# A change to a kernel

A Trainium2 kernel in Tile for eight cores. Each change is traced through the code before it is run; then its result is given, and at the end why.

## The inputs

From the reference program:

~~~python
kernel_name = 'mk_adaln_d1_jaxref_r4_0a29e5'
_drawn_inputs = setup_float32
def setup_float32(seed: int=0):
    np.random.seed(seed)
    _w = jnp.asarray
    def _L0_attn_setup():
        import jax, jax.numpy as jnp
        import numpy as np
        B, C, L = (64, 128, 1024)
        key = jax.random.key(0)
        x = jax.random.normal(key, (B, C, L), dtype=jnp.float32)
        return {'x': x}
    _L0_attn_in = _L0_attn_setup()
    def _L0_ffn_setup():
        import jax, jax.numpy as jnp
        import numpy as np
        D_MODEL = 1024
        D_FF = 2752
        key = jax.random.key(0)
        k1, k2, k3, k4 = jax.random.split(key, 4)
        x = jax.random.normal(k1, (2, 512, D_MODEL), dtype=jnp.float32)
        W_gate = jax.random.normal(k2, (D_FF, D_MODEL), dtype=jnp.float32) * D_MODEL ** (-0.5)
        W_up = jax.random.normal(k3, (D_FF, D_MODEL), dtype=jnp.float32) * D_MODEL ** (-0.5)
        W_down = jax.random.normal(k4, (D_MODEL, D_FF), dtype=jnp.float32) * D_FF ** (-0.5)
        return {'x': x, 'W_gate': W_gate, 'W_up': W_up, 'W_down': W_down}
    _L0_ffn_in = _L0_ffn_setup()
    _L0_c = _w((lambda *s: np.random.randn(*s).astype(np.float32) * 0.05)(2, 1024))
    _L0_wmod = _w((lambda *s: np.random.randn(*s).astype(np.float32) * 0.05)(1024, 6 * 1024) * 1024 ** (-0.5))
    _d = {'L0_attn_x': _L0_attn_in['x'], 'L0_ffn_W_gate': _L0_ffn_in['W_gate'], 'L0_ffn_W_up': _L0_ffn_in['W_up'], 'L0_ffn_W_down': _L0_ffn_in['W_down'], 'L0_c': _L0_c, 'L0_wmod': _L0_wmod}
    _x0 = _d['L0_attn_x']
    _d['L0_attn_x'] = jax.random.normal(jax.random.fold_in(jax.random.key(0), 1), (2, 2048, 1024), dtype=_x0.dtype)
    del _x0
    return _d
def setup_float32(seed=0):
    import zlib
    import numpy as np
    out = dict(_drawn_inputs(seed))
    spreads = {}
    factors = {}
    for name, (base, spread) in spreads.items():
        noise = np.random.default_rng([zlib.crc32(name.encode()), seed]).standard_normal(out[name].shape)
        drawn = base * np.exp(spread * noise) if base else spread * noise
        out[name] = jnp.asarray(drawn.astype(out[name].dtype))
    for name, factor in factors.items():
        out[name] = (out[name] * factor).astype(out[name].dtype)
    return out
def setup_inputs():
    return {k: jnp.asarray(v).astype(jnp.bfloat16) for k, v in setup_float32(0).items()}
~~~

## The kernel

This version passes the check below.

~~~python
import numpy as np
import concourse.bass as bass
import concourse.tile as tile
from concourse import mybir
from concourse.masks import make_identity
from concourse.replica_groups import get_cc_xor_peer_info
ALL = ("core_a", "core_b", "hbm")
BF = mybir.dt.bfloat16
F32 = mybir.dt.float32
ACTF = mybir.ActivationFunctionType
ALU = mybir.AluOpType
GROUPS = [list(range(8))]
NB = 8
NJ = 21
LEFT = 64
CHUNKS = [[0, 1], [2, 3, 4], [5, 6, 7, 8, 9], [10, 11, 12, 13, 14], [15, 16, 17, 18, 19, 20, 21]]
WDCH = [list(range(0, 11)), list(range(11, 22))]
def input_shard_spec():
    return {
        "L0_attn_x": (None, ALL, None),
        "L0_ffn_W_gate": (None, ALL),
        "L0_ffn_W_up": (None, ALL),
        "L0_ffn_W_down": (ALL, None),
    }
def kernel(tc, ins, outs):
    nc = tc.nc
    x_d = ins["L0_attn_x"]
    wg_d = ins["L0_ffn_W_gate"]
    wu_d = ins["L0_ffn_W_up"]
    wd_d = ins["L0_ffn_W_down"]
    c_d = ins["L0_c"]
    wm_d = ins["L0_wmod"]
    out = outs[0]
    sel_d = nc.inline_tensor(np.kron(np.eye(2), np.tile(np.eye(5), (8, 1))).astype(np.float32), name="sel_tab")
    hl_d = nc.inline_tensor(np.kron(np.eye(8), np.tile(np.eye(2), (2, 1))).astype(np.float32), name="hl_tab")
    big = tc.tile_pool(name="big", bufs=1)
    per = tc.tile_pool(name="per", bufs=1)
    wrk = tc.tile_pool(name="wrk", bufs=3)
    with big as big, per as per, wrk as wrk, tc.tile_pool(name="drp", bufs=1, space=bass.MemoryType.DRAM) as drp:
        A0 = 0
        B0 = 45056
        C0 = B0 + 47104
        D0 = C0 + 22528
        E0 = D0 + 5120
        F0 = E0 + 8192
        H20 = F0 + 11008
        X10 = H20 + 8192
        XK0 = X10 + 8192
        def tl(pool, shape, dt, name, **k):
            return pool.tile(shape, dt, name=name, **k)
        ch_cols = [sum(256 if j < NJ else 128 for j in ch) for ch in CHUNKS]
        ch_off = [A0, A0 + 8192, A0 + 20480, B0, B0 + 20480]
        st_off = [0, 1024, 2560, 5120, 7680]
        V, SC, GP, PE = nc.vector, nc.scalar, nc.gpsimd, nc.tensor
        SC.preload_act_table_set("natural_log_exp_and_others")
        c_sb = tl(per, [16, 128], BF, "c_sb")
        SC.dma_start(c_sb[:], c_d[:, :].rearrange("b (k p) -> (b k) p", p=128))
        sel = tl(per, [80, 10], F32, "sel")
        hl = tl(per, [32, 16], F32, "hl")
        selb = tl(per, [80, 10], BF, "selb")
        SC.dma_start(sel[:], sel_d[:, :])
        SC.dma_start(hl[:], hl_d[:, :])
        pid = nc.sync.partition_id()
        xs = tl(big, [128, 4, 1024], BF, "xs", offset=B0)
        for i in (0, 2, 1, 3):
            nc.sync.dma_start(xs[:, i, :], x_d[i // 2, (i % 2) * 128:(i % 2 + 1) * 128, :])
        wm = [tl(big, [128, 8, 384], BF, f"wm{h}", offset=B0 + 8192 + 6144 * h) for h in range(2)]
        def load_wm(h):
            for u in range(2):
                nc.sync.dma_start(
                    wm[h][:, 4 * u:4 * u + 4, :],
                    wm_d[512 * u:512 * (u + 1), bass.ds(pid * 384 + 3072 * h, 384)].rearrange("(k p) c -> p k c", p=128))
        NE = 5
        wgu_e = [tl(big, [128, NE * 128], BF, f"w_e{u}", offset=D0 + 2560 * u) for u in range(2)]
        LN = NJ - 2 * NE
        LR = NJ - NE
        w_c1 = [tl(big, [128, NE * 4, 32], BF, f"w_c1{u}", offset=B0 + 20480 + 1280 * u) for u in range(2)]
        w_lt = [tl(big, [128, LN * 4, 32], BF, f"w_lt{u}", offset=B0 + 23040 + 2816 * u) for u in range(2)]
        w_lf = [tl(big, [128, 2, 32], BF, f"w_lf{u}", offset=B0 + 28672 + 128 * u) for u in range(2)]
        wd_e = tl(big, [128, 4, NE * 32], BF, "wd_e", offset=C0 + 12288)
        wd_r = tl(big, [128, 4, LR * 32], BF, "wd_r", offset=C0 + 12288 + 1280)
        wd_lf = tl(big, [128, 4, 32], BF, "wd_lf", offset=C0 + 12288 + 5376)
        def load_early(j0, j1):
            for w_sb, w_d in zip(wgu_e, (wg_d, wu_d)):
                v = w_d[0:NE * 128, :].rearrange("(p j) d -> p j d", j=NE)
                nc.sync.dma_start(w_sb[:, j0 * 128:j1 * 128].rearrange("p (j d) -> p j d", d=128), v[:, j0:j1, :])
        def load_squares(w_sb, w_d, j0, j1):
            v = w_d[NE * 128:NJ * 128, :].rearrange("(h r) d -> h r d", h=32)
            for i in range(4):
                nc.sync.dma_start(w_sb[32 * i:32 * i + 32], v[:, 4 * (j0 - NE):4 * (j1 - NE), 32 * i:32 * i + 32])
        def load_late():
            for w_sb, w_d in zip(w_c1, (wg_d, wu_d)):
                load_squares(w_sb, w_d, NE, 2 * NE)
            for w_sb, w_f, w_d in zip(w_lt, w_lf, (wg_d, wu_d)):
                load_squares(w_sb, w_d, 2 * NE, NJ)
                v = w_d[NJ * 128:2752, :].rearrange("(n h) d -> h n d", h=32)
                for i in range(4):
                    nc.sync.dma_start(w_f[32 * i:32 * i + 32], v[:, :, 32 * i:32 * i + 32])
            for i in range(4):
                for w_sb, o, n in ((wd_e, 0, NE * 32), (wd_r, NE * 128, LR * 32)):
                    nc.sync.dma_start(w_sb[32 * i:32 * i + 32], wd_d[:, o + n * i:o + n * (i + 1)].rearrange("(q a) f -> a q f", a=32))
            for i in range(4):
                nc.sync.dma_start(wd_lf[32 * i:32 * i + 32],
                                  wd_d[:, 2688 + 32 * (i % 2):2720 + 32 * (i % 2)].rearrange("(q a) f -> a q f", a=32))
        load_wm(0)
        load_early(0, NE)
        load_wm(1)
        ident = tl(per, [128, 128], BF, "ident")
        make_identity(nc, ident[:])
        oh = tl(per, [128, 64], BF, "oh")
        V.memset(oh[:], 0.0)
        V.memset(oh[:, 31:32], 1.0)
        ones = tl(per, [128, 128], BF, "ones")
        V.memset(ones[:], 1.0 / 1024.0)
        cst = tl(per, [128, 4, 128], BF, "cst")
        V.memset(cst[:], 0.0)
        for g in range(4):
            V.memset(cst[32 * g:32 * g + 32, g, :], 1.0 / 32.0)
        idf = tl(per, [128, 128], F32, "idf")
        make_identity(nc, idf[:])
        cse = tl(per, [128, 4, 128], BF, "cse")
        GP.memset(cse[:], 0.0)
        msk = tl(per, [128, 2], F32, "msk")
        for g in range(4):
            q = slice(32 * g, 32 * g + 32)
            GP.tensor_copy(cse[q, g, :].rearrange("p (r c) -> p r c", c=32),
                           ident[q, 32 * g:32 * g + 32].rearrange("p (r c) -> p r c", r=1).to_broadcast([32, 4, 32]))
            GP.tensor_scalar(msk[q, 0:1], ident[q, 32 * g + g // 2:32 * g + g // 2 + 1], -1.0, None, op0=ALU.mult)
            GP.tensor_copy(msk[q, 1:2], ident[q, 32 * g + 2 + g // 2:32 * g + 3 + g // 2])
        epst = tl(per, [128, 1], F32, "epst")
        V.memset(epst[:], 1e-5)
        stage = [tl(big, [128, ch_cols[i]], BF, f"stage{i}", offset=F0 + st_off[i]) for i in range(5)]
        stage_d = [tl(per, [128, 11, 128], BF, f"stage_d{i}") for i in range(2)]
        x1T = tl(big, [128, NB, 512], BF, "x1T", offset=X10)
        h2 = tl(big, [128, NB, 512], BF, "h2", offset=H20)
        strow = tl(big, [128, 2, 256], BF, "strow", offset=B0 + 36864)
        K1 = tl(per, [128, 3, 8], F32, "K1")
        K2 = tl(per, [128, 3, 8], F32, "K2")
        K3 = tl(per, [128, 3, 8], F32, "K3")
        K4 = tl(per, [128, 3, 8], F32, "K4")
        AS = tl(per, [128, 8, 32], BF, "AS")
        GP.memset(AS[:], 0.0)
        GP.memset(K2[:, 2, :], 0.0)
        GP.memset(K3[:, 0, :], 0.0)
        def first_chunk(i, alloc):
            pt = alloc([128, 1024], BF, "ptw")
            for n, (j, u) in enumerate((j, u) for j in CHUNKS[i] for u in range(2)):
                PE.transpose(pt[:, 128 * n:128 * n + 128], wgu_e[u][:, j * 128:(j + 1) * 128], ident[:])
            return lambda ev, a, b: ev(stage[i][:, a:b], pt[:, a:b])
        def turn_w(i, part=None):
            js = [j for j in CHUNKS[i] if j < NJ]
            src = w_c1 if i == 2 else w_lt
            o = js[0] - (NE if i == 2 else 2 * NE)
            dst = stage[i][:, 0:len(js) * 256].rearrange("p (j u h n) -> p j u n h", u=2, n=4, h=32)
            for n in range(*(part or (0, 2 * len(js)))):
                u, q = n // len(js), n % len(js)
                V.transpose(dst[:, q, u], src[u][:, 4 * (o + q):4 * (o + q) + 4, :])
            if len(js) < len(CHUNKS[i]):
                for u in range(2):
                    V.transpose(stage[i][:, len(js) * 256 + 64 * u:len(js) * 256 + 64 * u + 64],
                                w_lf[u][:].rearrange("p n d -> p (n d)"))
        def turn_wd(js):
            for j in js:
                if j < NE:
                    V.transpose(stage_d[j // 11][:, j % 11, :], wd_e[:].rearrange("p q (h j) -> p j q h", j=NE)[:, j])
                elif j < NJ:
                    V.transpose(stage_d[j // 11][:, j % 11, :],
                                wd_r[:].rearrange("p q (h j n) -> p j q h n", h=8, n=4)[:, j - NE])
                else:
                    V.transpose(stage_d[j // 11][:, j % 11, :], wd_lf[:].rearrange("p q h -> p (q h)"))
        wgu = [None] * 5
        def send_chunk(i):
            wgu[i] = tl(big, [128, 8, ch_cols[i]], BF, f"wgu{i}", offset=ch_off[i])
            with tc.collective(replica_groups=GROUPS, shared_outs=[wgu[i][:]], sems=1, stream=f"w{i % 2}") as cc:
                inc = cc.remote_dma_broadcast_einops(wgu[i][:], stage[i][:], remote_sem=cc.sems[0], repeat="R p f -> S p R f")
                cc.wait_inc(cc.sems[0], inc, acquire=[wgu[i][:]])
        psA = tc.tile_pool(name="psA", bufs=1, space=bass.MemoryType.PSUM)
        ET = mybir.EngineType
        sched = tc.manual_schedule(engines={ET.PE, ET.DVE, ET.Activation, ET.Pool})
        sched.__enter__()
        with psA as ps:
            def trt(shape, dt, name):
                return tl(ps, shape, dt, name, tag="tr", bufs=2)
            def rowt(name):
                return tl(ps, [128, 512], F32, name, tag="row", bufs=2)
            def xbt(name, shape=(128, 512), dt=F32):
                return tl(ps, list(shape), dt, name, tag="xb", bufs=4)
            G0 = tl(per, [32, 384], F32, "modG0")
            open0 = tc.collective(replica_groups=GROUPS, shared_outs=[G0[:]], sems=1, stream="mod0")
            cc0 = open0.__enter__()
            z = tl(big, [128, 4, 1024], BF, "z", offset=B0 + 20480)
            mv = tl(per, [128, 4, 2], F32, "mv")
            rs = tl(per, [128, 4], F32, "rs")
            junk = tl(big, [128, 1024], BF, "junk", offset=C0 + 20480)
            nm = tl(per, [128, 2], F32, "nm")
            qaa = tl(big, [128, 2, 1024], BF, "qaa", offset=C0)
            qab = tl(big, [128, 2, 1024], BF, "qab", offset=C0 + 4096)
            qbb = tl(big, [128, 2, 1024], BF, "qbb", offset=C0 + 8192)
            st = [tl(per, [128, 2, 6], F32, f"st{i}") for i in range(4)]
            def bn(i, h):
                V.bn_stats(st[i][:, h, :], xs[:, i, 512 * h:512 * (h + 1)])
            def aggr(i):
                V.bn_aggr(mv[:, i, :], st[i][:].rearrange("p a b -> p (a b)"))
            def rstd(i, sc=1.0):
                SC.activation(rs[:, i:i + 1], mv[:, i, 1:2], ACTF.Ln, bias=epst[:], scale=sc)
                SC.activation(rs[:, i:i + 1], rs[:, i:i + 1], ACTF.Exp, scale=-0.5)
            def zap(i):
                V.tensor_scalar(z[:, i, :], xs[:, i, :], mv[:, i, 0:1], rs[:, i:i + 1], op0=ALU.subtract, op1=ALU.mult)
            sp = xbt("sp")
            seen = [0]
            def tsum(q, t, src):
                for g in range(4):
                    PE.matmul(sp[32 * g:32 * g + 32, 0:256], oh[:, 31 - q:63 - q], src[:, t, 256 * g:256 * (g + 1)],
                              start=(seen[0] == 0), stop=(seen[0] == 9), tile_position=(0, 32 * g), skip_group_check=True)
                seen[0] += 1
            cT = tl(per, [128, 16], F32, "cT")
            th = tl(per, [128, 16], F32, "th")
            scT = tl(per, [128, 2, 16], BF, "scT")
            ps_c = trt([128, 16], BF, "ps_c")
            PE.transpose(ps_c[:], c_sb[:], ident[0:16, 0:16])
            bn(0, 0)
            bn(0, 1)
            aggr(0)
            SC.activation(junk[:], xs[:, 2, :], ACTF.Copy, accum_out=nm[:, 0:1])
            rstd(0)
            SC.activation(th[:], ps_c[:], ACTF.Exp, scale=-1.0)
            bn(1, 0)
            V.tensor_scalar(nm[:, 1:2], nm[:, 0:1], -1.0 / 1024.0, None, op0=ALU.mult)
            V.tensor_scalar(mv[:, 2, 0:1], nm[:, 0:1], 1.0 / 1024.0, None, op0=ALU.mult)
            SC.activation(junk[:], xs[:, 2, :], ACTF.Square, bias=nm[:, 1:2], accum_out=mv[:, 2, 1:2])
            bn(1, 1)
            aggr(1)
            V.tensor_copy(cT[:], ps_c[:])
            GP.tensor_scalar(th[:], th[:], 1.0, None, op0=ALU.add)
            zap(0)
            V.reciprocal(th[:], th[:])
            GP.tensor_tensor(th[:], th[:], cT[:], op=ALU.mult)
            GP.tensor_copy(scT[:, 0, :], th[:])
            GP.tensor_tensor(scT[:, 1, :], th[:], scT[:, 0, :], op=ALU.subtract)
            rstd(2, 1.0 / 1024.0)
            rstd(1)
            bn(3, 0)
            zap(2)
            GP.tensor_tensor(qbb[:, 0, :], z[:, 2, :], z[:, 2, :], op=ALU.mult)
            bn(3, 1)
            aggr(3)
            zap(1)
            SC.activation(qaa[:, 0, :], z[:, 0, :], ACTF.Square)
            rstd(3)
            V.tensor_tensor(qab[:, 0, :], z[:, 0, :], z[:, 2, :], op=ALU.mult)
            zap(3)
            V.tensor_tensor(qab[:, 1, :], z[:, 1, :], z[:, 3, :], op=ALU.mult)
            SA, CA, GA = range(3)
            scv = scT[:].rearrange("p u (b k) -> p (u b) k", k=8)
            def mod_rows(h, copy):
                pm = rowt(f"pm{h}")
                for k in range(8):
                    for g in range(4):
                        PE.matmul(pm[32 * g:32 * g + 4, 0:96], scv[:, :, k], wm[h][:, k, 96 * g:96 * (g + 1)], start=(k == 0), stop=(k == 7),
                                  tile_position=(0, 32 * g), skip_group_check=True)
                row = tl(per, [4, 384], (F32, BF)[h], f"modrow{h}")
                parts = [lambda g=g, copy=copy: (copy or V.tensor_copy)(row[:, 96 * g:96 * g + 96], pm[32 * g:32 * g + 4, 0:96]) for g in range(4)]
                if copy is None:
                    return row, parts
                for f in parts:
                    f()
                return row
            def mod_send(h, row):
                if h == 0:
                    inc = cc0.remote_dma_broadcast_einops(G0[:], row[:], remote_sem=cc0.sems[0], repeat="R b f -> S (R b) f")
                    cc0.wait_inc(cc0.sems[0], inc, acquire=[G0[:]])
                    open0.__exit__(None, None, None)
                    return G0
                G = tl(per, [32, 384], BF, f"modG{h}")
                with tc.collective(replica_groups=GROUPS, shared_outs=[G[:]], sems=1, stream=f"mod{h}") as cc:
                    inc = cc.remote_dma_broadcast_einops(G[:], row[:], remote_sem=cc.sems[0], repeat="R b f -> S (R b) f")
                    cc.wait_inc(cc.sems[0], inc, acquire=[G[:]])
                return G
            hlb = tl(per, [32, 16], BF, "hlb")
            def mod_mm(h, G, alloc):
                pc = alloc(f"pc{h}")[:, 0:48].rearrange("p (j c) -> p j c", j=3)
                for j in range(3):
                    PE.matmul(pc[:, j, :], G[:, j * 128:(j + 1) * 128], (hl, hlb)[h][:], start=True, stop=True)
                return pc
            def mod_take(h, pc):
                m = tl(per, [128, 2, 3, 8], F32, f"mod{h}")
                for b in range(2):
                    V.tensor_copy(
                        m[:, b].rearrange("p c k -> p (c k)").rearrange("p (r j) -> p r j", j=3),
                        pc.rearrange("p j (r b) -> p b r j", b=2)[:, b])
                return m
            za, zb = z[:, 0:2, :], z[:, 2:4, :]
            ptz = {}
            def z_tr(blk, alloc=None):
                pt = trt([128, 2, 512], BF, "ptz") if alloc is None else alloc("ptz", [128, 2, 512], BF)
                for u in range(2):
                    for i in range(4):
                        PE.transpose(pt[:, u, i * 128:(i + 1) * 128], z[:, i, (blk + u) * 128:(blk + u + 1) * 128], ident[:])
                ptz[blk] = pt
            warm = trt([128, 512], F32, "warm")
            for _ in range(44):
                PE.matmul(warm[:, 0:128], ident[:], ident[:], start=True, stop=True)
            QAA, QAB, QBB, QZA, QZB = range(5)
            tsum(QZA, 0, za)
            tsum(QZB, 0, zb)
            mod_send(0, mod_rows(0, SC.copy))
            SC.activation(qaa[:, 1, :], z[:, 1, :], ACTF.Square)
            V.tensor_tensor(qbb[:, 1, :], z[:, 3, :], z[:, 3, :], op=ALU.mult)
            tsum(QAA, 0, qaa)
            tsum(QZA, 1, za)
            ev0, ev1 = [first_chunk(i, lambda sh, dt, nm: tl(ps, sh, dt, nm, tag="xb", bufs=4)) for i in range(2)]
            tsum(QAB, 0, qab)
            tsum(QBB, 0, qbb)
            tsum(QZB, 1, zb)
            z_tr(6)
            z_tr(0)
            tsum(QAB, 1, qab)
            tsum(QAA, 1, qaa)
            tsum(QBB, 1, qbb)
            ev0(V.tensor_copy, 0, ch_cols[0])
            ev1(V.tensor_copy, 0, ch_cols[1])
            V.tensor_copy(selb[:], sel[:])
            GP.tensor_copy(hlb[:], hl[:])
            SC.copy(strow[:, 0, :], sp[:, 0:256])
            pc0 = mod_mm(0, G0, rowt)
            V.tensor_tensor(strow[:, 1, :], sp[:, 0:256], strow[:, 0, :], op=ALU.subtract)
            stG = [tl(big, [80, 512], BF, f"stG{x}", offset=E0 + 1024 * x) for x in range(2)]
            with tc.collective(replica_groups=GROUPS, shared_outs=[q[:] for q in stG], sems=1, stream="stat") as cc:
                inc = 0
                for g in range(4):
                    inc += cc.remote_dma_broadcast_einops(
                        stG[g // 2][40 * (g % 2):40 * (g % 2) + 40, :], strow[32 * g:32 * g + 5].rearrange("p u f -> p (u f)"),
                        remote_sem=cc.sems[0], repeat="R q f -> S (R q) f")
                cc.wait_inc(cc.sems[0], inc, acquire=[q[:] for q in stG])
            def clamp(eng, dst, src, shape, fill=()):
                m = tl(wrk, shape, F32, "cl_m", tag="cl_m")
                s = tl(wrk, shape, F32, "cl_s", tag="cl_s")
                fill = iter(fill)
                eng.scalar_tensor_tensor(m[:], src, -1.0, src, op0=ALU.mult, op1=ALU.max)
                next(fill, lambda: None)()
                eng.tensor_scalar(m[:], m[:], 0.25, None, op0=ALU.max)
                eng.tensor_scalar(s[:], src, 0.0, 2.0, op0=ALU.is_ge, op1=ALU.mult)
                next(fill, lambda: None)()
                eng.scalar_tensor_tensor(dst, s[:], -1.0, m[:], op0=ALU.add, op1=ALU.mult)
                next(fill, lambda: None)()
            NP = 4
            dg = tl(big, [128, 2, NB, 128], BF, "dg", offset=B0 + 8192)
            xb = [None] * NB
            def base_x(k):
                xb[k] = trt([128, 512], F32, f"xb{k}") if k in (6, 7) else (rowt if k in (4, 5) else xbt)(f"xb{k}")
                for i in range(4):
                    PE.matmul(xb[k][:, i * 128:(i + 1) * 128], xs[:, i, k * 128:(k + 1) * 128], ident[:], start=(i == 0), stop=False,
                              skip_group_check=True)
            def base_g(k):
                for b in range(2):
                    PE.matmul(xb[k][:, 256 * b:256 * (b + 1)], dg[:, b, k, :], hT[:, k, 256 * b:256 * (b + 1)], start=False,
                              stop=(k >= 6), skip_group_check=True)
            mod = mod_take(0, pc0)
            row1, rp = mod_rows(1, None)
            z_tr(2, xbt)
            z_tr(4, xbt)
            for k in (0, 1):
                base_x(k)
            A1 = tl(per, [128, 2, 8], F32, "A1")
            V.tensor_scalar(A1[:], mod[:, :, CA, :], 1.0, None, op0=ALU.add)
            g1 = tl(per, [128, 2, 8], F32, "g1")
            gg = tl(per, [128, 2, 8], F32, "gg")
            clamp(V, g1[:], mod[:, :, GA, :], [128, 2, 8], rp[:3])
            V.tensor_scalar(gg[:], g1[:], 2.0, None, op0=ALU.mult)
            rp[3]()
            Aa, Ab, sa_, sb_ = A1[:, 0, :], A1[:, 1, :], mod[:, 0, SA, :], mod[:, 1, SA, :]
            GP.tensor_tensor(K1[:, 0, :], Aa, Aa, op=ALU.mult)
            GP.tensor_tensor(K1[:, 1, :], Aa, Ab, op=ALU.mult)
            GP.tensor_tensor(K1[:, 2, :], Ab, Ab, op=ALU.mult)
            GP.tensor_tensor(K2[:, 1, :], Aa, sb_, op=ALU.mult)
            GP.tensor_tensor(K3[:, 1, :], Ab, sa_, op=ALU.mult)
            hT = tl(big, [128, NB, 512], BF, "hT", offset=B0 + 28672)
            Dt = tl(big, [128, NB, 256], BF, "Dt", offset=C0 + 12288)
            def h_half(blk, u, eng=SC, bs=(0, 1)):
                if blk not in ptz:
                    z_tr(blk)
                pt, k = ptz[blk], blk + u
                for b in bs:
                    hs = slice(256 * b, 256 * b + 256)
                    if eng is SC:
                        SC.activation(hT[:, k, hs], pt[:, u, hs], ACTF.Identity, bias=mod[:, b, SA, k:k + 1], scale=A1[:, b, k:k + 1])
                    else:
                        V.tensor_scalar(hT[:, k, hs], pt[:, u, hs], A1[:, b, k:k + 1], mod[:, b, SA, k:k + 1],
                                        op0=ALU.mult, op1=ALU.add)
            def h_blocks(blk, eng):
                for u in range(2):
                    h_half(blk, u, eng)
            def dmake(k):
                V.tensor_tensor(Dt[:, k, :], hT[:, k, 256:512], hT[:, k, 0:256], op=ALU.subtract)
            def dgmake(eng, k):
                eng.tensor_tensor(dg[:, :, k, :], ident[:].rearrange("p (b c) -> p b c", b=1).to_broadcast([128, 2, 128]),
                                  gg[:, :, k:k + 1].to_broadcast([128, 2, 128]), op=ALU.mult)
            V.scalar_tensor_tensor(K2[:, 0, :], Aa, 2.0, sa_, op0=ALU.mult, op1=ALU.mult)
            V.scalar_tensor_tensor(K3[:, 2, :], Ab, 2.0, sb_, op0=ALU.mult, op1=ALU.mult)
            V.scalar_tensor_tensor(K4[:, 0, :], sa_, 2048.0, sa_, op0=ALU.mult, op1=ALU.mult)
            V.scalar_tensor_tensor(K4[:, 1, :], sa_, 2048.0, sb_, op0=ALU.mult, op1=ALU.mult)
            V.scalar_tensor_tensor(K4[:, 2, :], sb_, 2048.0, sb_, op0=ALU.mult, op1=ALU.mult)
            h_blocks(6, SC)
            h_half(0, 0, V)
            G1 = mod_send(1, row1)
            dgmake(GP, 0)
            send_chunk(0)
            for k in (6, 1, 2):
                dgmake(GP, k)
            for k in (7, 4, 3, 5):
                dgmake(GP, k)
            pq = rowt("ps_q")
            ps_q = pq[:, 0:40].rearrange("p (q k) -> p q k", k=8)
            E = tl(per, [128, 2, 2, 8], F32, "E")
            for _ in range(8):
                PE.matmul(pq[:, 128:256], ident[:], ident[:], start=True, stop=True)
            for x in range(2):
                for w in range(2):
                    for u in range(2):
                        PE.matmul(ps_q[:, :, 4 * x + w:4 * x + w + 3:2].rearrange("p q i -> p i q"),
                                  stG[x][:, 256 * u + 128 * w:256 * u + 128 * w + 128], selb[:], start=(u == 0), stop=(u == 1))
            h_half(2, 0)
            h_half(2, 1)
            T = tl(per, [128, 3, 3, 8], F32, "T")
            S3 = tl(per, [128, 3, 8], F32, "S3")
            M = tl(per, [128, 2, 8], F32, "M")
            A2 = tl(per, [128, 2, 8], F32, "A2")
            SB, CB, GB = range(3)
            kap = tl(per, [128, 2, 8], F32, "kap")
            h_half(0, 1, V, (0,))
            V.tensor_tensor(T[:, 0], ps_q[:, 0:3, :], K1[:], op=ALU.mult)
            for t, (q, K) in enumerate(((QZA, K2), (QZB, K3))):
                V.tensor_tensor(T[:, 1 + t], K[:], ps_q[:, q:q + 1, :].to_broadcast([128, 3, 8]), op=ALU.mult)
            V.tensor_tensor(T[:, 0], T[:, 0], K4[:], op=ALU.add)
            V.tensor_tensor(T[:, 1], T[:, 1], T[:, 2], op=ALU.add)
            h_half(0, 1, V, (1,))
            V.tensor_tensor(S3[:], T[:, 0], T[:, 1], op=ALU.add)
            V.tensor_tensor(M[:], S3[:, 0:2, :], S3[:, 1:3, :], op=ALU.max)
            V.tensor_tensor(E[:, 0], S3[:, 0:2, :], M[:], op=ALU.subtract)
            V.tensor_tensor(E[:, 1], S3[:, 1:3, :], M[:], op=ALU.subtract)
            SC.activation(E[:], E[:], ACTF.Exp, scale=float(2048.0 ** -0.5))
            h_blocks(4, SC)
            for k in (4, 5, 6, 7):
                GP.tensor_tensor(Dt[:, k, :], hT[:, k, 256:512], hT[:, k, 0:256], op=ALU.subtract)
            send_chunk(1)
            base_x(6)
            base_g(0)
            base_g(6)
            base_x(7)
            base_g(1)
            base_x(2)
            base_g(2)
            pc1 = mod_mm(1, G1, rowt)
            base_g(7)
            base_x(4)
            dmake(0)
            V.tensor_tensor(M[:], E[:, 0], E[:, 1], op=ALU.add)
            V.reciprocal(M[:], M[:])
            dmake(1)
            V.tensor_tensor(M[:], M[:], g1[:], op=ALU.mult)
            V.tensor_tensor(kap[:, 0, :], E[:, 1, 0, :], M[:, 0, :], op=ALU.mult)
            V.scalar_tensor_tensor(kap[:, 1, :], E[:, 0, 1, :], -1.0, M[:, 1, :], op0=ALU.mult, op1=ALU.mult)
            dk = tl(big, [128, 2, 6, 128], BF, "dk", offset=C0)
            def dkmake(k):
                for b in range(2):
                    V.tensor_scalar(dk[:, b, k, :], ident[:], kap[:, b, k:k + 1], None, op0=ALU.mult)
            def kapply(k):
                for b in range(2):
                    PE.matmul(xb[k][:, 256 * b:256 * (b + 1)], dk[:, b, k, :], Dt[:, k, :], start=False, stop=True,
                              skip_group_check=True)
                SC.copy(x1T[:, k, :], xb[k][:])
            def stt(k):
                for b in range(2):
                    V.scalar_tensor_tensor(x1T[:, k, 256 * b:256 * (b + 1)], Dt[:, k, :], kap[:, b, k:k + 1],
                                           xb[k][:, 256 * b:256 * (b + 1)], op0=ALU.mult, op1=ALU.add)
            sqs = {k: tl(big, [128, 512], BF, f"sq{k}", offset=C0 + 4096 + 1024 * k) for k in range(8)}
            def square(eng, k):
                if eng is SC:
                    SC.activation(sqs[k][:], x1T[:, k, :], ACTF.Square)
                else:
                    eng.tensor_tensor(sqs[k][:], x1T[:, k, :], x1T[:, k, :], op=ALU.mult)
            sumn = [0]
            def sums(w, k):
                src = (x1T[:, k, :], sqs[k][:])[w]
                for g in range(4):
                    PE.matmul(ps_s[w][32 * g:32 * g + 32, 0:128], ones[:, 0:32], src[:, 128 * g:128 * g + 128],
                              start=(sumn[0] % NB == 0), stop=(sumn[0] % NB == NB - 1), tile_position=(0, 32 * g), skip_group_check=True)
                sumn[0] += 1
            a2x = tl(big, [128, NB, 512], BF, "a2x", offset=B0 + 37888)
            def scale(k):
                for b in range(2):
                    hs = slice(256 * b, 256 * b + 256)
                    V.tensor_scalar(a2x[:, k, hs], x1T[:, k, hs], A2[:, b, k:k + 1], None, op0=ALU.mult)
            korder = [0, 1, 2, 3, 6, 4, 5, 7]
            def raw(k):
                for g in range(4):
                    PE.matmul(pr[g][:], wgu[0][:, k, 128 * g:128 * (g + 1)], a2x[:, k, :], start=(k == korder[0]), stop=False,
                              skip_group_check=True)
            dkmake(0)
            kapply(0)
            base_g(4)
            dkmake(1)
            kapply(1)
            base_x(3)
            base_g(3)
            square(GP, 0)
            dmake(2)
            dkmake(2)
            mod2 = mod_take(1, pc1)
            kapply(2)
            square(GP, 1)
            dmake(3)
            dkmake(3)
            kapply(3)
            V.tensor_scalar(A2[:], mod2[:, :, CB, :], 1.0, None, op0=ALU.add)
            base_x(5)
            base_g(5)
            scale(0)
            dkmake(4)
            dkmake(5)
            pr = [xbt(f"pr{g}") for g in range(4)]
            square(SC, 2)
            raw(0)
            kapply(4)
            kapply(5)
            scale(1)
            raw(1)
            square(SC, 3)
            stt(6)
            square(SC, 4)
            scale(2)
            stt(7)
            square(SC, 6)
            square(SC, 5)
            V.tensor_copy(AS[:, :, 0:2].rearrange("p k b -> p b k"), A2[:])
            V.tensor_copy(AS[:, :, 2:4].rearrange("p k b -> p b k"), mod2[:, :, SB, :])
            ps_s = [rowt("ps_m"), rowt("ps_s")]
            raw(2)
            scale(3)
            square(V, 7)
            raw(3)
            for w in range(2):
                for k in (0, 1, 2, 3, 4, 6, 5, 7):
                    sums(w, k)
            pas = trt([128, 128], F32, "pas")
            for k in range(NB):
                for g in range(4):
                    PE.matmul(pas[32 * g:32 * g + 32, :], AS[:, k, :], wgu[0][:, k, 128 * g:128 * (g + 1)],
                              start=(k == 0), stop=(k == NB - 1), tile_position=(0, 32 * g), skip_group_check=True)
            scale(6)
            scale(4)
            scale(5)
            scale(7)
            load_late()
            mean = tl(big, [128, 512], BF, "mean", offset=C0 + 18432)
            rst = tl(big, [128, 512], BF, "rst", offset=C0 + 19456)
            Rm = tl(big, [128, 512], BF, "Rm", offset=C0 + 20480)
            msq = tl(per, [128, 128], F32, "msq")
            sgm = tl(per, [128, 128], F32, "sgm")
            r0 = tl(per, [128, 128], F32, "r0")
            sml = tl(per, [128, 3, 128], BF, "sml")
            def spread(alloc, nm_, table, i):
                pb = alloc(nm_)
                for g in range(4):
                    PE.matmul(pb[:, 128 * g:128 * g + 128], table[:, g, :], sml[:, i, :],
                              start=(g == 0), stop=(g == 3), skip_group_check=True)
                return pb
            def trf(n):
                return trt([128, 512], F32, n)
            def xm(k, eng=V):
                eng.tensor_tensor(h2[:, k, :], x1T[:, k, :], mean[:], op=ALU.subtract)
            SC.activation(msq[:], ps_s[0][:, 0:128], ACTF.Square)
            turn_w(2, (0, 3))
            V.tensor_copy(sml[:, 0, :], ps_s[0][:, 0:128])
            V.tensor_scalar(r0[:], ps_s[0][:, 0:128], msk[:, 0:1], None, op0=ALU.mult)
            V.tensor_tensor(msq[:], ps_s[1][:, 0:128], msq[:], op=ALU.subtract)
            turn_w(2, (3, 8))
            SC.activation(msq[:], msq[:], ACTF.Ln, bias=epst[:])
            SC.activation(sml[:, 1, :], msq[:], ACTF.Exp, scale=-0.5)
            SC.activation(sgm[:], msq[:], ACTF.Exp, scale=0.5)
            pb0 = spread(trf, "ps_b0", cst, 0)
            SC.copy(mean[:], pb0[:])
            asb = tl(per, [128, 128], BF, "asb")
            SC.copy(asb[:], pas[:])
            raw(6)
            V.scalar_tensor_tensor(sml[:, 2, :], sgm[:], msk[:, 1:2], r0[:], op0=ALU.mult, op1=ALU.add)
            turn_w(2, (8, 9))
            for k in (6, 7):
                xm(k, GP)
            for k in range(2):
                xm(k)
            turn_w(2, (9, 10))
            send_chunk(2)
            for k in range(2, 6):
                xm(k)
            pb1 = spread(rowt, "ps_b1", cst, 1)
            SC.copy(rst[:], pb1[:])
            raw(4)
            pbr = spread(rowt, "ps_br", cse, 2)
            SC.copy(Rm[:], pbr[:])
            raw(5)
            raw(7)
            for g in range(4):
                PE.matmul(pr[g][:], asb[32 * g:32 * g + 32, :], Rm[32 * g:32 * g + 32, :], start=False, stop=True,
                          tile_position=(32 * g, 0), skip_group_check=True)
            g2 = tl(per, [128, 2, 8], F32, "g2")
            g2r = tl(per, [16, 128], F32, "g2r")
            gbd = drp.tile([2, 1024], F32, name="gbd")
            def aff(k):
                eng = GP if k in (2, 4, 6) else V
                eng.tensor_scalar(h2[:, k, 0:256], h2[:, k, 0:256], A2[:, 0, k:k + 1], mod2[:, 0, SB, k:k + 1], op0=ALU.mult, op1=ALU.add)
            for k in range(NB):
                V.tensor_tensor(h2[:, k, :], h2[:, k, :], rst[:], op=ALU.mult)
                SC.activation(h2[:, k, 256:512], h2[:, k, 256:512], ACTF.Identity, bias=mod2[:, 1, SB, k:k + 1], scale=A2[:, 1, k:k + 1])
                if k:
                    aff(k - 1)
            aff(NB - 1)
            actvs = [tl(big, [128, 12, 512], BF, "actv0", offset=C0), tl(big, [128, 10, 512], BF, "actv1", offset=C0 + 12288)]
            def actv(j):
                return actvs[0][:, j, :] if j < 12 else actvs[1][:, j - 12, :]
            for j in range(2):
                tg = tl(wrk, [128, 512], F32, "tg", tag="tg", bufs=2)
                V.tensor_tensor(tg[:], pr[2 * j][:], rst[:], op=ALU.mult)
                sg = tl(wrk, [128, 512], BF, "sg", tag="t512", bufs=5)
                SC.activation(sg[:], tg[:], ACTF.Silu)
                tu = tl(wrk, [128, 512], F32, "tg", tag="tg", bufs=2)
                V.tensor_tensor(tu[:], pr[2 * j + 1][:], rst[:], op=ALU.mult)
                V.tensor_tensor(actv(j), tu[:], sg[:], op=ALU.mult)
        psB = tc.tile_pool(name="psB", bufs=1, space=bass.MemoryType.PSUM, reuse_waits="tile")
        with psB as ps:
            nmm = [0]
            tags = [("mc", 2), ("mc", 2), ("mb", 2), ("mb", 2)] + [("ma", 4)] * 4
            for tg_, bf_ in (("ma", 4), ("mb", 2), ("mc", 2)):
                tl(ps, [128, 512], F32, f"{tg_}_first", tag=tg_, bufs=bf_)
            def mmt(name, shape=(128, 512), dt=F32):
                tag, bufs = tags[nmm[0] % 8]
                nmm[0] += 1
                return tl(ps, list(shape), dt, name, tag=tag, bufs=bufs)
            x1k = tl(big, [128, 4, 1024], BF, "x1k", offset=XK0)
            y = tl(big, [128, 4, 4, NB, 32], BF, "y", offset=B0 + 37888)
            def residual(k):
                V.transpose(y[:, :, :, k, :].rearrange("p n t d -> p t n d"), x1T[:, k, :])
            def residual_move():
                for i in range(4):
                    for n in range(4):
                        nc.sync.dma_start(
                            x1k[32 * n:32 * n + 32].rearrange("p t (k i d) -> p (t k) i d", i=4, d=32)[:, :, i, :],
                            y[32 * i:32 * i + 32, n].rearrange("p t k d -> p (t k) d"))
            def wcol(j):
                for i, ch in enumerate(CHUNKS):
                    if j in ch:
                        return wgu[i], (j - ch[0]) * 256
            gb = tl(big, [128, 2, 1024], F32, "gb", offset=E0)
            def gate_rows():
                pgt = mmt("pgt", (16, 128))
                PE.matmul(pgt[:], g2[:].rearrange("p b k -> p (b k)"), idf[:], start=True, stop=True)
                V.tensor_copy(g2r[:], pgt[:])
                nc.sync.dma_start(gbd[:].rearrange("b (k p) -> (b k) p", p=128), g2r[:])
                for b in range(2):
                    nc.sync.dma_start(gb[:, b, :], gbd[b:b + 1, :].to_broadcast([128, 1024]))
            extra = {4: [lambda k=k: residual(k) for k in range(4)], 5: [*[lambda k=k: residual(k) for k in range(4, 8)], residual_move],
                     3: [lambda: turn_w(3), lambda: send_chunk(3)],
                     7: [lambda: turn_w(4), lambda: send_chunk(4)],
                     8: [lambda: turn_wd(range(0, 6))], 9: [lambda: turn_wd(range(6, 11))],
                     10: [lambda: turn_wd(range(11, 17))], 11: [lambda: turn_wd(range(17, 22))],
                     12: [lambda: clamp(V, g2[:], mod2[:, :, GB, :], [128, 2, 8])], 13: [gate_rows]}
            groups = [[j] for j in range(2, NJ)]
            def leftover():
                wt, o = wcol(21)
                pl = mmt("pl")
                for r in range(NB):
                    PE.matmul(pl[:], wt[:, r, o:o + 128], h2[:, r, :], start=(r == 0), stop=(r == 7))
                sg = tl(wrk, [128, 512], BF, "sg", tag="t512", bufs=5)
                up = tl(wrk, [64, 512], BF, "up", tag="up", bufs=1)
                SC.activation(sg[0:64, :], pl[0:64, :], ACTF.Silu)
                SC.copy(up[:], pl[64:128, :])
                V.tensor_tensor(actv(21)[0:64], up[:], sg[0:64, :], op=ALU.mult)
                SC.copy(actv(21)[64:128], actv(21)[0:64])
            for grp in groups:
                if grp[0] == NJ - 1:
                    leftover()
                pg = {}
                for j in grp:
                    pg[j] = (mmt("pg"), mmt("pu"))
                for r in range(NB):
                    for j in grp:
                        wt, o = wcol(j)
                        PE.matmul(pg[j][0][:], wt[:, r, o:o + 128], h2[:, r, :], start=(r == 0), stop=(r == 7))
                        PE.matmul(pg[j][1][:], wt[:, r, o + 128:o + 256], h2[:, r, :], start=(r == 0), stop=(r == 7))
                for j in grp:
                    sg = tl(wrk, [128, 512], BF, "sg", tag="t512", bufs=5)
                    SC.activation(sg[:], pg[j][0][:], ACTF.Silu)
                    V.tensor_tensor(actv(j), pg[j][1][:], sg[:], op=ALU.mult)
                for f in extra.get(grp[-1], ()):
                    f()
            wd = [tl(big, [128, 8, 11, 128], BF, f"wd{i}", offset=A0 + 22528 * i) for i in range(2)]
            with tc.collective(replica_groups=GROUPS, shared_outs=[wd[0][:], wd[1][:]], sems=2, stream="wd") as cc:
                incs = []
                for i in range(2):
                    incs.append(cc.remote_dma_broadcast_einops(
                        wd[i][:].rearrange("p r a b -> p r (a b)"), stage_d[i][:].rearrange("p a b -> p (a b)"),
                        remote_sem=cc.sems[i], repeat="R p f -> S p R f"))
                for i in range(2):
                    cc.wait_inc(cc.sems[i], incs[i], acquire=[wd[i][:]])
            pieces = [(t, h * 512, 512) for t in range(4) for h in range(2)]
            pieces = pieces[:-1] + [(3, 512, 256), (3, 768, 256)]
            obs = []
            off = 0
            pos = {}
            def leftovers(ids):
                for i in ids:
                    pos[i] = mmt("po")
                for i in ids:
                    t, d0_, w = pieces[i]
                    p = slice(64 * (i % 2), 64 * (i % 2) + 64)
                    PE.matmul(pos[i][:, 0:w], actv(21)[p, t * 128:(t + 1) * 128], wd[1][p, d0_ // 128:(d0_ + w) // 128, 10, :],
                              start=True, stop=False, tile_position=(64 * (i % 2), 0), skip_group_check=True)
            leftovers(range(6))
            for i, (t, d0_, w) in enumerate(pieces):
                if i == 3:
                    leftovers(range(6, len(pieces)))
                b = t // 2
                ds = slice(d0_, d0_ + w)
                po = pos[i]
                for j in range(NJ):
                    PE.matmul(po[:, 0:w], actv(j)[:, t * 128:(t + 1) * 128],
                              wd[j // 11][:, d0_ // 128:(d0_ + w) // 128, j % 11, :], start=False, stop=(j == NJ - 1),
                              skip_group_check=True)
                ob = tl(big, [128, w], BF, f"ob{len(obs)}", offset=F0 + off)
                off += 2 * w
                tmp = tl(wrk, [128, 512], BF, "tmp", tag="t512", bufs=5)
                V.tensor_tensor(tmp[:, 0:w], po[:, 0:w], gb[:, b, ds], op=ALU.mult)
                V.tensor_tensor(ob[:], tmp[:, 0:w], x1k[:, t, ds], op=ALU.add)
                obs.append(ob)
            sched.__exit__(None, None, None)
            rec_off = [B0 + 7168 * i for i in range(6)] + [H20, X10, X10 + 3584]
            recs = [tl(big, [128, 7, w], BF, f"rec{i}", offset=rec_off[i]) for i, (_, _, w) in enumerate(pieces)]
            with tc.collective(replica_groups=GROUPS, shared_outs=[q[:] for q in recs], sems=len(recs), stream="out") as cc:
                for arm in tc.SwitchCoreId(engines=[ET.Pool, ET.SP], n=128):
                    rank = arm.logical % 8
                    chip = arm.logical - rank
                    if rank:
                        peer = get_cc_xor_peer_info(arm.logical, rank)
                        for i, ob in enumerate(obs):
                            cc.remote_dma(recs[i][:, rank - 1, :], ob[:], remote_sem=cc.sems[i], pid=peer.peer_pid,
                                          routing_id=peer.peer_routing_id, dma_engine_mask=peer.peer_dma_mask)
                    else:
                        cc.wait_entry_barrier(synchronizes=[])
                        inc = sum(get_cc_xor_peer_info(chip + q, q).peer_dma_mask.bit_count() for q in range(1, 8))
                        for i, (t, d0_, w) in enumerate(pieces):
                            ov = out[t // 2].rearrange("(r t p) d -> t p r d", r=8, t=2)[t % 2][:, :, d0_:d0_ + w]
                            cc.wait_inc(cc.sems[i], inc, acquire=[recs[i][:]])
                            nc.sync.dma_start(ov[:, 0, :], obs[i][:])
                            nc.sync.dma_start(ov[:, 1:8, :], recs[i][:])
~~~

## The check

Each version is built for the chip and then run in the instruction-level simulator with its race detector on. The run must end, and the outputs must be finite and agree with the reference within bounds. A version can fail by a data race, a semaphore race, a deadlock, NaN or inf, wrong values, a read of memory that it has not written, or a refusal by the build. The simulator fills memory that was never written with NaN and refuses most reads of bytes that still belong to an earlier tile. Tile gives a tile its slot at its first write; tiles of one tag take their slots in the order in which the code first writes them, while other ready work may be reordered; a deadlock over slots is found when the kernel is built. The race detector takes semaphore waits and drains, with what follows from them, as order. Queue order serves between TensorE's matmuls and transposes, except in the row-tile case below; on another engine it does not order a compute instruction's write after an earlier compute instruction's read, whatever the distance. It also counts as data races, when nothing orders them, two engines on one PSUM bank and 32-partition quadrant, reads included; two matmuls from different row tiles of one tiling mode into one bank and quadrant; and two Pool instructions in which different Q7 cores both read or both write the same 16 partitions, the cores being counted from each operand's start partition. A wait on an engine's compute instruction covers its earlier compute instructions. Most reads of SBUF or PSUM bytes last written under another tensor's name are refused, padding included.

## Change 1, to the kernel above

~~~diff
--- before.py
+++ after.py
@@ -135,13 +135,14 @@
         h2 = tl(big, [128, NB, 512], BF, "h2", offset=H20)
         strow = tl(big, [128, 2, 256], BF, "strow", offset=B0 + 36864)
         K1 = tl(per, [128, 3, 8], F32, "K1")
-        K2 = tl(per, [128, 3, 8], F32, "K2")
-        K3 = tl(per, [128, 3, 8], F32, "K3")
-        K4 = tl(per, [128, 3, 8], F32, "K4")
+        K23 = tl(per, [128, 2, 3, 8], F32, "K23")
+        K2, K3 = K23[:, 0], K23[:, 1]
+        T = tl(per, [128, 4, 3, 8], F32, "T")
+        K4 = T[:, 3]
         AS = tl(per, [128, 8, 32], BF, "AS")
         GP.memset(AS[:], 0.0)
-        GP.memset(K2[:, 2, :], 0.0)
-        GP.memset(K3[:, 0, :], 0.0)
+        GP.memset(K23[:, 0, 2, :], 0.0)
+        GP.memset(K23[:, 1, 0, :], 0.0)
         def first_chunk(i, alloc):
             pt = alloc([128, 1024], BF, "ptw")
             for n, (j, u) in enumerate((j, u) for j in CHUNKS[i] for u in range(2)):
@@ -282,12 +283,15 @@
                 for j in range(3):
                     PE.matmul(pc[:, j, :], G[:, j * 128:(j + 1) * 128], (hl, hlb)[h][:], start=True, stop=True)
                 return pc
-            def mod_take(h, pc):
+            def mod_take(h, pc, now=True):
                 m = tl(per, [128, 2, 3, 8], F32, f"mod{h}")
-                for b in range(2):
-                    V.tensor_copy(
-                        m[:, b].rearrange("p c k -> p (c k)").rearrange("p (r j) -> p r j", j=3),
-                        pc.rearrange("p j (r b) -> p b r j", b=2)[:, b])
+                parts = [lambda b=b: V.tensor_copy(
+                    m[:, b].rearrange("p c k -> p (c k)").rearrange("p (r j) -> p r j", j=3),
+                    pc.rearrange("p j (r b) -> p b r j", b=2)[:, b]) for b in range(2)]
+                if not now:
+                    return m, parts
+                for f in parts:
+                    f()
                 return m
             za, zb = z[:, 0:2, :], z[:, 2:4, :]
             ptz = {}
@@ -405,10 +409,15 @@
             G1 = mod_send(1, row1)
             dgmake(GP, 0)
             send_chunk(0)
-            for k in (6, 1, 2):
+            for k in (6, 1, 2, 7):
                 dgmake(GP, k)
-            for k in (7, 4, 3, 5):
+            def dmake_p(k):
+                GP.tensor_tensor(Dt[:, k, :], hT[:, k, 256:512], hT[:, k, 0:256], op=ALU.subtract)
+            dmake_p(2)
+            for k in (3, 5):
                 dgmake(GP, k)
+            def dg1(b, k):
+                V.tensor_scalar(dg[:, b, k, :], ident[:], gg[:, b, k:k + 1], None, op0=ALU.mult)
             pq = rowt("ps_q")
             ps_q = pq[:, 0:40].rearrange("p (q k) -> p q k", k=8)
             E = tl(per, [128, 2, 2, 8], F32, "E")
@@ -421,7 +430,6 @@
                                   stG[x][:, 256 * u + 128 * w:256 * u + 128 * w + 128], selb[:], start=(u == 0), stop=(u == 1))
             h_half(2, 0)
             h_half(2, 1)
-            T = tl(per, [128, 3, 3, 8], F32, "T")
             S3 = tl(per, [128, 3, 8], F32, "S3")
             M = tl(per, [128, 2, 8], F32, "M")
             A2 = tl(per, [128, 2, 8], F32, "A2")
@@ -429,37 +437,41 @@
             kap = tl(per, [128, 2, 8], F32, "kap")
             h_half(0, 1, V, (0,))
             V.tensor_tensor(T[:, 0], ps_q[:, 0:3, :], K1[:], op=ALU.mult)
-            for t, (q, K) in enumerate(((QZA, K2), (QZB, K3))):
-                V.tensor_tensor(T[:, 1 + t], K[:], ps_q[:, q:q + 1, :].to_broadcast([128, 3, 8]), op=ALU.mult)
-            V.tensor_tensor(T[:, 0], T[:, 0], K4[:], op=ALU.add)
-            V.tensor_tensor(T[:, 1], T[:, 1], T[:, 2], op=ALU.add)
-            h_half(0, 1, V, (1,))
-            V.tensor_tensor(S3[:], T[:, 0], T[:, 1], op=ALU.add)
+            V.tensor_tensor(T[:, 1:3], K23[:], ps_q[:, 3:5, :].rearrange("p (t r) k -> p t r k", r=1).to_broadcast([128, 2, 3, 8]), op=ALU.mult)
+            dg1(0, 4)
+            V.tensor_reduce(S3[:].rearrange("p q k -> p (q k)"), T[:].rearrange("p t q k -> p (q k) t"), axis=mybir.AxisListType.X, op=ALU.add)
+            dg1(1, 4)
             V.tensor_tensor(M[:], S3[:, 0:2, :], S3[:, 1:3, :], op=ALU.max)
             V.tensor_tensor(E[:, 0], S3[:, 0:2, :], M[:], op=ALU.subtract)
             V.tensor_tensor(E[:, 1], S3[:, 1:3, :], M[:], op=ALU.subtract)
+            h_half(0, 1, V, (1,))
             SC.activation(E[:], E[:], ACTF.Exp, scale=float(2048.0 ** -0.5))
             h_blocks(4, SC)
             for k in (4, 5, 6, 7):
-                GP.tensor_tensor(Dt[:, k, :], hT[:, k, 256:512], hT[:, k, 0:256], op=ALU.subtract)
+                dmake_p(k)
             send_chunk(1)
             base_x(6)
             base_g(0)
             base_g(6)
+            pcr = rowt("pc1")
+            base_x(4)
+            pc1 = mod_mm(1, G1, lambda _: pcr)
+            base_x(2)
+            base_g(2)
             base_x(7)
             base_g(1)
-            base_x(2)
-            base_g(2)
-            pc1 = mod_mm(1, G1, rowt)
             base_g(7)
-            base_x(4)
+            base_g(4)
+            V.tensor_tensor(M[:], E[:, 0], E[:, 1], op=ALU.add)
             dmake(0)
-            V.tensor_tensor(M[:], E[:, 0], E[:, 1], op=ALU.add)
             V.reciprocal(M[:], M[:])
             dmake(1)
             V.tensor_tensor(M[:], M[:], g1[:], op=ALU.mult)
+            mod2, takes = mod_take(1, pc1, False)
+            takes[0]()
             V.tensor_tensor(kap[:, 0, :], E[:, 1, 0, :], M[:, 0, :], op=ALU.mult)
             V.scalar_tensor_tensor(kap[:, 1, :], E[:, 0, 1, :], -1.0, M[:, 1, :], op0=ALU.mult, op1=ALU.mult)
+            takes[1]()
             dk = tl(big, [128, 2, 6, 128], BF, "dk", offset=C0)
             def dkmake(k):
                 for b in range(2):
@@ -498,21 +510,18 @@
                               skip_group_check=True)
             dkmake(0)
             kapply(0)
-            base_g(4)
             dkmake(1)
             kapply(1)
             base_x(3)
             base_g(3)
             square(GP, 0)
-            dmake(2)
+            V.tensor_scalar(A2[:], mod2[:, :, CB, :], 1.0, None, op0=ALU.add)
             dkmake(2)
-            mod2 = mod_take(1, pc1)
             kapply(2)
             square(GP, 1)
             dmake(3)
             dkmake(3)
             kapply(3)
-            V.tensor_scalar(A2[:], mod2[:, :, CB, :], 1.0, None, op0=ALU.add)
             base_x(5)
             base_g(5)
             scale(0)
~~~

### Trace

1. The hunks in the diff's order.
   - Constants: K2 and K3 become views of `K23` [128,2,3,8]; `T` grows to [128,4,3,8], is made early, and `K4 = T[:, 3]`. The two Pool memsets move to K23.
   - `mod_take` gains `now`; with False it returns the tile and two closures.
   - Pool part: `dgmake` runs for 0, 6, 1, 2, 7, then `dmake_p(2)` (reads hT[:,2], writes Dt[:,2]), then 3, 5. `dg1` is a Vector form for dg[:, b, 4].
   - Softmax part: the old T is dropped, one product fills T[:,1:3], a `tensor_reduce` fills S3, and dg1(0,4), dg1(1,4) sit between. `h_half(0, 1, V, (1,))` moves later.
   - PE order: 6, g0, g6, x4, pc1, x2, g2, x7, g1, g7, g4. The tag `row` tiles pc1 and xb4 swap first writes. mod2 is taken earlier.
   - Tail: the later `base_g(4)`, `dmake(2)` and `mod_take(1, pc1)` go; the A2 line moves up.

2. K views. `K2[:, 1, :]` is K23[:,0,1,:]. The six cells of K23: [0,2] and [1,0] by Pool memset, [0,1] and [1,1] by the Pool products `Aa*sb_` and `Ab*sa_`, [0,0] and [1,2] by the two Vector `scalar_tensor_tensor` lines. All precede the read `K23[:]`. K4's three rows go into T[:,3] by Vector lines before the reduce. Every cell of T is written: [0], [1:3], [3]. Closed.

3. Is the new arithmetic the old one? QZA=3 and QZB=4, so `ps_q[:, 3:5, :]` viewed as [128,2,1,8] and broadcast to [128,2,3,8] multiplies K23[:,0] by QZA and K23[:,1] by QZB, as before. The product has one PSUM input, which the Trainium skill's PSUM page allows, and three free dims per operand, which fits the three 3-D patterns of a tensor_tensor. The reduce input `p (q k) t` has 24 elements of step 1 and t of step 24 with count 4. It yields T0+T1+T2+K4, in fp32, to 24 outputs. S3 is the same sum in another order. Closed.

4. Is dg complete? k = 0, 6, 1, 2, 7, 3, 5 come from Pool and 4 from `dg1(0, 4)` and `dg1(1, 4)`. `dg1` writes ident times gg[:, b, 4], the same value as `dgmake`. Its bytes at B0+8192 were wm0's; Vector has by then read pc0 and pq, which PE wrote after its last read of wm0 in `mod_rows(0)`. `base_g(4)` runs once, after `base_g(7)`; both dg1 calls and `h_blocks(4, SC)` are written before it. Closed.

5. Tag `row`, two slots. First writes in order: pm0, pc0, pm1, ps_q, xb4, pc1, xb5, ps_m, ps_s. `pcr = rowt("pc1")` is only a call, so xb4 is first written before pc1. pm0 takes slot 0, pc0 slot 1, pm1 slot 0, ps_q slot 1. xb4 takes pm1's slot, freed by the row copies rp. pc1 takes ps_q's, freed by the reads into T[:,0] and T[:,1:3]. Can xb5 then be placed? xb4 stays until `kapply(4)`, which PE issues after `base_x(5)`. The free slot is pc1's, given back by takes[0] and takes[1]. Those need only pc1's matmuls, earlier on PE. Slots come from a free pool, so xb5 gets that one. A strict rotation would instead wait on xb4 and lock, but a free pool is what is described. Closed with that condition.

6. Tag `tr`. base_x(6) takes ptz6's slot after `h_blocks(6, SC)`. base_x(7) needs ptz0's slot, freed by `h_half(0, 1, V, (1,))`, now after the E subtractions. Those need T, ps_q and K only, so PE's wait on it ends. xb2 takes ptz2's slot after `h_half(2, ...)` on the Activation engine. No cycle shows from these lines alone.

7. dmake moves. Dt[:,k] writers after the change: 4, 5, 6, 7 from `dmake_p` after `h_blocks(4, SC)`; 0, 1, 3 from Vector; 2 from `dmake_p(2)` alone, since Vector's `dmake(2)` is deleted. Who writes hT[:,2] before `dmake_p(2)`? Writers of hT in code order: `h_blocks(6, SC)` gives k = 6 and 7; `h_half(0, 0, V)` gives k = 0. Next come `mod_send(1, row1)`, `dgmake(GP, 0)`, `send_chunk(0)`, the dgmakes for 6, 1, 2, 7, and then `dmake_p(2)`. The call `h_half(2, 0)`, with `k = blk + u` = 2, stands below the stG matmuls, that is, after it.

8. Could the scheduler still run the read after the write? Dependencies follow the order in which instructions are traced. With the read traced first, `h_half(2, 0)` is a write after that read and waits for Pool. Pool and Activation are both in the `manual_schedule` set, so nothing moves the read down Pool's queue either. The read therefore always comes first, and it is ordered, so it is not a race.

9. What do those bytes hold? hT starts at B0+28672, so hT[:,2] is B0+30720 to B0+31744. Earlier occupants of the big region: xs ends at B0+8192, wm1 at B0+20480, z at B0+28672, and strow begins at B0+36864. w_lt, w_lf and y reach into the range, but they are loaded or written later (`load_late()` comes after the scale calls). wgu3 and wgu4 are later too. So nothing has ever written these bytes when Pool reads 256:512 and 0:256 of them. The simulator has NaN there.

10. Does anything repair Dt[:,2]? `dmake(2)` was the only other writer and it is gone. `kapply(2)` multiplies dk by Dt[:,2] into xb2 and copies it to x1T[:,2]. NaN would then go on to the sums and to every output row.

11. Remaining places. takes[0] and takes[1] fill mod2 before A2 reads it, and A2 precedes `scale(0)`. mod2's later readers (`aff`, the Activation line in the same loop, AS, `clamp`) come after. The new A2 position follows the takes on the same engine. These close.

12. Weighing. Steps 2 to 6 and 11 give no fault. Step 7 gives one that is met on every schedule: Pool reads hT[:,2] before its writer is issued, on bytes never written. The forecast is a read of never-written memory, with NaN in the output as the form it would take if only the value were caught.

Verdict before the run: it reads memory that it has not written, or goes out of bounds (chance of passing: 3 in 100).

### Result

The version read memory that it had not written, or went out of bounds.

~~~text
concourse.bass_interp.WorkerFailure: Worker process crashed during simulation: 1 (exit code 1), 2 (exit code 1), 3 (exit code 1), 4 (exit code 1), 5 (exit code 1), 6 (exit code 1), 7 (exit code 1), 8 (exit code 1)
Worker 1 raised RuntimeError: Attempt to read data for sbuf tensor hT_521 (id: 73) accessed memory that's uninitialized
(The other workers' errors are in this exception's `raised`, and on stderr.)
~~~

## Trying a fix

Step 7 found this fault: hT in the message is the source of `dmake_p(2)`, traced ahead of `h_half(2, 0)`. A repair must put the subtraction into `Dt[:, 2, :]` below that writer. Moving the one line keeps it on Pool; every other hT block is already written before its reader.

~~~diff
--- before.py
+++ after.py
@@ -414,5 +414,4 @@
             def dmake_p(k):
                 GP.tensor_tensor(Dt[:, k, :], hT[:, k, 256:512], hT[:, k, 0:256], op=ALU.subtract)
-            dmake_p(2)
             for k in (3, 5):
                 dgmake(GP, k)
@@ -430,4 +429,5 @@
                                   stG[x][:, 256 * u + 128 * w:256 * u + 128 * w + 128], selb[:], start=(u == 0), stop=(u == 1))
             h_half(2, 0)
+            dmake_p(2)
             h_half(2, 1)
             S3 = tl(per, [128, 3, 8], F32, "S3")
~~~

`h_half(2, 0)` writes both halves of hT[:, 2], so Pool now waits for Activation and reads written bytes. The new risk is a cycle through Pool's queue: the wait needs only ptz2, mod and A1, all produced without later Pool work. No tile or space is added. Dt[:, 2] is still ready before `kapply(2)`. A second fault hidden by the early stop, in the reduce or the tag `row` order, is the main remaining doubt. Chance of passing: 88 in 100.

The patched version passed the check.

The run confirms that the early `dmake_p(2)` was the fault and that nothing behind it fails the check; the patched version was not run on a chip. The patch cures: Pool now reads bytes that Activation has written. It gives up the early start, and the dgmakes for 3 and 5 now stand ahead of the subtraction in Pool's queue. Moving them below it too would keep the change's order.

## Why change 1 failed

Dependencies follow written order: a read traced above its producer is kept above it, so the producer waits for the read. The rule comes from the trace's account of the scheduler and from the code. In the passing kernel Vector's `dmake(2)` stood far below the writer, which protected the slice.

A chip would be harmed (not run): the failing code leaves `Dt[:, 2, :]` computed from leftover bytes and never rewritten, and `kapply(2)` feeds it to the output.

The trace in hindsight. Step 7 decided it, by asking who writes `hT[:,2]` before `dmake_p(2)`; step 8 rightly excluded a race. Two steps are false in part. Step 9 says "w_lt, w_lf and y reach into the range": w_lt ends at B0+28672, w_lf at B0+28928, and y starts at B0+37888, so none overlaps B0+30720 to B0+31744. The conclusion there stands, since all are written later anyway. Step 6 also files `xb2` and `ptz2` under the tag `tr`, though both come from `xbt` and have the tag `xb`; the wait it names for them is the right one. Step 5's list leaves out `ps_b1` and `ps_br`, the last two tiles of the tag `row`, which does not touch its argument. Step 5 rested on a free slot pool; the patched version keeps the same `row` order, so its build and run settle that doubt. The closures of steps 3, 4 and 6 concern lines that the patched version also has. The run showed no second fault.

To carry over. When a step is moved earlier in the code, on its own engine or onto another, list the writer of each slice it reads and check that the writer stands above it in the code; Tile orders a later-written producer after the read instead of before it.
